# First raw-Bass version of a fused cross-attention and 16-expert gated FFN layer with hand-placed semaphores on five engines

A Trainium2 kernel in raw Bass, reviewed for correctness before it was run.

## The reference

~~~python
import numpy as np
import jax
import jax.numpy as jnp
def _softmax(x, axis=-1):
    return jax.nn.softmax(x, axis=axis)
def _gelu(x):
    return jax.nn.gelu(x, approximate=True)
def _silu(x):
    return jax.nn.silu(x)
def _sigmoid(x):
    return jax.nn.sigmoid(x)
def _layernorm(x, axis=-1, eps=1e-05):
    m = jnp.mean(x, axis=axis, keepdims=True)
    v = jnp.var(x, axis=axis, keepdims=True)
    return (x - m) / jnp.sqrt(v + eps)
def _scatter_add(tgt, idx, src, axis=0):
    return tgt.at[idx].add(src)
def _segment_sum(src, seg, n):
    return jax.ops.segment_sum(src, seg, n)
kernel_name = 'mk_xattn_ffn_d1_seqx_r8_edcace'
def setup_inputs(seed: int=0):
    np.random.seed(seed)
    _w = jnp.asarray
    def _rec_inputs():
        import jax
        import jax.numpy as jnp
        _rk = jax.random.key(seed)
        x = 7.22e-05 + 1 * jax.random.normal(jax.random.fold_in(_rk, 1), (2, 512, 128), jnp.float32)
        _lenS = 512 - jax.random.randint(jax.random.fold_in(_rk, 7), (2,), 0, max(1, 512 // 4) + 1, jnp.int32)
        _lenS2 = 32 - jax.random.randint(jax.random.fold_in(_rk, 8), (2,), 0, max(1, 32 // 4) + 1, jnp.int32)
        _ctx_768P = jax.random.normal(jax.random.fold_in(_rk, 11), (2, 16, 96), jnp.float32)
        _ctx_768c = jax.random.dirichlet(jax.random.fold_in(_rk, 511), 0.3 * jnp.ones((16,), jnp.float32), (2, 32))
        _ctx_768t = jnp.einsum('bsk,bkd->bsd', _ctx_768c, _ctx_768P)
        _ctx_768t = _ctx_768t * jax.lax.rsqrt(jnp.mean(jnp.square(_ctx_768t)) + 1e-12) * 0.953939
        ctx_768 = 2.09791e-05 + 1.00001 * (_ctx_768t + 0.3 * jax.random.normal(jax.random.fold_in(_rk, 611), (2, 32, 96), jnp.float32))
        return (x, ctx_768)
    x, ctx_768 = _rec_inputs()
    def _L0_xattn_setup():
        import jax, jax.numpy as jnp
        import numpy as np
        IN_DIM = 128
        CTX_DIM = 96
        NUM_HEADS = 16
        HEAD_DIM = IN_DIM // NUM_HEADS
        SCALE = 1.0 / float(np.sqrt(HEAD_DIM))
        key = jax.random.key(seed)
        ks = jax.random.split(key, 10)
        B, NQ, NKV = (8, 128, 64)
        s_in = 1.0 / float(np.sqrt(IN_DIM))
        s_ctx = 1.0 / float(np.sqrt(CTX_DIM))
        return {'x': jax.random.normal(ks[0], (B, NQ, IN_DIM), dtype=jnp.float32), 'context': jax.random.normal(ks[1], (B, NKV, CTX_DIM), dtype=jnp.float32), 'Wq': jax.random.normal(ks[2], (IN_DIM, IN_DIM), dtype=jnp.float32) * s_in, 'bq': jax.random.normal(ks[3], (IN_DIM,), dtype=jnp.float32) * 0.01, 'Wk': jax.random.normal(ks[4], (IN_DIM, CTX_DIM), dtype=jnp.float32) * s_ctx, 'bk': jax.random.normal(ks[5], (IN_DIM,), dtype=jnp.float32) * 0.01, 'Wv': jax.random.normal(ks[6], (IN_DIM, CTX_DIM), dtype=jnp.float32) * s_ctx, 'bv': jax.random.normal(ks[7], (IN_DIM,), dtype=jnp.float32) * 0.01, 'Wo': jax.random.normal(ks[8], (IN_DIM, IN_DIM), dtype=jnp.float32) * s_in, 'bo': jax.random.normal(ks[9], (IN_DIM,), dtype=jnp.float32) * 0.01}
    _L0_xattn_all = _L0_xattn_setup()
    _L0_xattn_in = {k: v for k, v in _L0_xattn_all.items() if k in ('Wq', 'bq', 'Wk', 'bk', 'Wv', 'bv', 'Wo', 'bo')}
    del _L0_xattn_all
    def _L0_ffn_setup():
        import jax, jax.numpy as jnp
        import numpy as np
        H = 128
        I = 128
        E = 16
        K = 4
        LIMIT = 7.0
        ALPHA = 1.702
        EPS = 1e-05
        key = jax.random.key(seed)
        ks = jax.random.split(key, 8)
        x = jax.random.normal(ks[0], (2, 64, H), dtype=jnp.float32)
        norm_scale = jnp.ones((H,), dtype=jnp.float32)
        wg = jax.random.normal(ks[1], (H, E), dtype=jnp.float32) * 0.02
        bg = jax.random.normal(ks[2], (E,), dtype=jnp.float32) * 0.02
        w1 = jax.random.normal(ks[3], (E, H, 2 * I), dtype=jnp.float32) * 0.02
        b1 = jax.random.normal(ks[4], (E, 2 * I), dtype=jnp.float32) * 0.02
        w2 = jax.random.normal(ks[5], (E, I, H), dtype=jnp.float32) * 0.02
        b2 = jax.random.normal(ks[6], (E, H), dtype=jnp.float32) * 0.02
        return {'x': x, 'norm_scale': norm_scale, 'wg': wg, 'bg': bg, 'w1': w1, 'b1': b1, 'w2': w2, 'b2': b2}
    _L0_ffn_all = _L0_ffn_setup()
    _L0_ffn_in = {k: v for k, v in _L0_ffn_all.items() if k in ('norm_scale', 'wg', 'bg', 'w1', 'b1', 'w2', 'b2')}
    del _L0_ffn_all
    return {'x': x, 'ctx_768': ctx_768, 'L0_xattn_Wq': _L0_xattn_in['Wq'], 'L0_xattn_bq': _L0_xattn_in['bq'], 'L0_xattn_Wk': _L0_xattn_in['Wk'], 'L0_xattn_bk': _L0_xattn_in['bk'], 'L0_xattn_Wv': _L0_xattn_in['Wv'], 'L0_xattn_bv': _L0_xattn_in['bv'], 'L0_xattn_Wo': _L0_xattn_in['Wo'], 'L0_xattn_bo': _L0_xattn_in['bo'], 'L0_ffn_norm_scale': _L0_ffn_in['norm_scale'], 'L0_ffn_wg': _L0_ffn_in['wg'], 'L0_ffn_bg': _L0_ffn_in['bg'], 'L0_ffn_w1': _L0_ffn_in['w1'], 'L0_ffn_b1': _L0_ffn_in['b1'], 'L0_ffn_w2': _L0_ffn_in['w2'], 'L0_ffn_b2': _L0_ffn_in['b2']}
def reference(x, ctx_768, L0_xattn_Wq, L0_xattn_bq, L0_xattn_Wk, L0_xattn_bk, L0_xattn_Wv, L0_xattn_bv, L0_xattn_Wo, L0_xattn_bo, L0_ffn_norm_scale, L0_ffn_wg, L0_ffn_bg, L0_ffn_w1, L0_ffn_b1, L0_ffn_w2, L0_ffn_b2):
    import jax
    import jax.numpy as jnp
    def _L0_xattn_ref(x, context, Wq, bq, Wk, bk, Wv, bv, Wo, bo):
        import jax, jax.numpy as jnp
        import numpy as np
        IN_DIM = 128
        CTX_DIM = 96
        NUM_HEADS = 16
        HEAD_DIM = IN_DIM // NUM_HEADS
        SCALE = 1.0 / float(np.sqrt(HEAD_DIM))
        q = x @ Wq.T + bq
        k = context @ Wk.T + bk
        v = context @ Wv.T + bv
        B, NQ, _ = q.shape
        NKV = k.shape[1]
        q = q.reshape(B, NQ, NUM_HEADS, HEAD_DIM)
        k = k.reshape(B, NKV, NUM_HEADS, HEAD_DIM)
        v = v.reshape(B, NKV, NUM_HEADS, HEAD_DIM)
        attn = jnp.einsum('bihd,bjhd->bhij', q, k) * SCALE
        attn = jax.nn.softmax(attn, axis=-1)
        out = jnp.einsum('bhij,bjhd->bihd', attn, v)
        out = out.reshape(B, NQ, IN_DIM)
        return out @ Wo.T + bo
    def _L0_ffn_ref(x, norm_scale, wg, bg, w1, b1, w2, b2):
        import jax, jax.numpy as jnp
        import numpy as np
        H = 128
        I = 128
        E = 16
        K = 4
        LIMIT = 7.0
        ALPHA = 1.702
        EPS = 1e-05
        shape = x.shape
        xf = x.reshape(-1, shape[-1])
        xn = xf * jax.lax.rsqrt(jnp.mean(xf * xf, axis=-1, keepdims=True) + EPS) * norm_scale
        logits = xn @ wg + bg
        vals, idx = jax.lax.top_k(logits, K)
        gates = jax.nn.softmax(vals, axis=-1)
        gate_full = jnp.einsum('tke,tk->te', jax.nn.one_hot(idx, E, dtype=gates.dtype), gates)
        h = jnp.einsum('th,ehd->etd', xn, w1) + b1[:, None, :]
        a = jnp.minimum(h[..., ::2], LIMIT)
        b = jnp.clip(h[..., 1::2], -LIMIT, LIMIT)
        s = a * jax.nn.sigmoid(ALPHA * a) * (b + 1.0)
        y = jnp.einsum('eti,eih->eth', s, w2) + b2[:, None, :]
        t = jnp.einsum('eth,te->th', y, gate_full)
        return x + t.reshape(shape)
    x = x + _L0_xattn_ref(_layernorm(x, axis=-1), ctx_768, L0_xattn_Wq, L0_xattn_bq, L0_xattn_Wk, L0_xattn_bk, L0_xattn_Wv, L0_xattn_bv, L0_xattn_Wo, L0_xattn_bo)
    x = x + _L0_ffn_ref(_layernorm(x, axis=-1), L0_ffn_norm_scale, L0_ffn_wg, L0_ffn_bg, L0_ffn_w1, L0_ffn_b1, L0_ffn_w2, L0_ffn_b2)
    return x
_drawn_inputs = setup_inputs
def setup_inputs(seed=0):
    import zlib
    import numpy as np
    out = dict(_drawn_inputs(seed))
    spreads = {'L0_ffn_norm_scale': (1.0, 0.6)}
    factors = {'L0_xattn_bq': 8.0,
     'L0_xattn_bk': 64.0,
     'L0_xattn_bv': 6.711,
     'L0_xattn_bo': 5.798,
     'L0_ffn_wg': 8.0,
     'L0_ffn_bg': 8.0,
     'L0_ffn_w1': 8.0,
     'L0_ffn_b1': 8.0,
     'L0_ffn_w2': 8.0,
     'L0_ffn_b2': 23.607}
    for name, (base, spread) in spreads.items():
        noise = np.random.default_rng([zlib.crc32(name.encode()), seed]).standard_normal(out[name].shape)
        drawn = base * np.exp(spread * noise) if base else spread * noise
        out[name] = jnp.asarray(drawn.astype(out[name].dtype))
    for name, factor in factors.items():
        out[name] = (out[name] * factor).astype(out[name].dtype)
    return out
~~~

## The kernel

A first version; none has passed the check yet.

The kernel computes LayerNorm, 16-head cross-attention, a second LayerNorm with RMS scaling, top-4 routing and all 16 gated experts for two sequences of 512 tokens, entirely on chip. Attention uses block-diagonal K and V so that all heads share wide matmuls, and a mask column supplies the softmax sums. The expert up-projections run as three FP32R products of split high and low parts; gates are broadcast through a three-way bf16 split, and the down-projections accumulate in two PSUM banks. The expert loop is software-pipelined over 32 (expert, batch) units, with weights double-buffered and the next expert's weights split on the Vector engine while the current one runs.

~~~python
import concourse.bass as bass
from concourse import mybir
from contextlib import ExitStack
FP32 = mybir.dt.float32
FP32R = mybir.dt.float32r
BF16 = mybir.dt.bfloat16
U32 = mybir.dt.uint32
ALU = mybir.AluOpType
ACT = mybir.ActivationFunctionType
AX = mybir.AxisListType
B = 2
T = 4
P = 128
N = T * P
D = 128
C = 96
KV = 32
H = 16
HD = D // H
G = 4
HG = H // G
VW = HD + 1
E = 16
I = 128
K = 4
TOP = 8
SCALE = 1.0 / float(HD) ** 0.5
EPS = 1e-5
LIMIT = 7.0
ALPHA = 1.702
GELU_AT_LIMIT = LIMIT / (1.0 + 2.718281828459045 ** (-ALPHA * LIMIT))
PACK = {}
_at = 0
for _name, _n in (("wqT", D), ("woT", D), ("ident", P), ("wg", E), ("head_mask", H), ("group_mask", HG),
                  ("iota", E), ("bq", 1), ("norm_scale", 1)):
    PACK[_name] = (_at, _at + _n)
    _at += _n
PACK_COLS = _at
CTX = {"wkT": (0, D), "wvT": (D, 2 * D), "ctxT": (2 * D, 2 * D + B * KV)}
CTX_COLS = 2 * D + B * KV
W1 = 2 * I
W2B = D + 2
WCOLS = W1 + W2B
def build(nc, x, pack, ctx, rows, b2, experts, out):
    st = ExitStack()
    with st:
        def sb(name, shape, dt=FP32):
            return st.enter_context(nc.sbuf_tensor(name, shape, dt))
        def sem(name):
            return st.enter_context(nc.semaphore(name))
        x_sb = sb("x_sb", [P, B, T, D])
        pk = sb("pk", [P, PACK_COLS])
        cx = sb("cx", [C + 1, CTX_COLS])
        row_sb = sb("row_sb", [P, D + E])
        b2_sb = sb("b2_sb", [E, D])
        w_sb = sb("w_sb", [P, E * WCOLS])
        def par(name):
            return pk[:, PACK[name][0]:PACK[name][1]]
        def cpar(name):
            return cx[:, CTX[name][0]:CTX[name][1]]
        ident = par("ident")
        half = sb("half", [P, T])
        ctx4 = sb("ctx4", [C + 1, B, G, KV])
        KT = sb("KT", [D, B, KV])
        KBD = sb("KBD", [D, B, H, KV])
        VBD = sb("VBD", [P, B, G, HG, VW])
        xb = sb("xb", [P, B, T, D])
        stats = sb("stats", [P, B, T, 6])
        mv = sb("mv", [P, B, T, 2])
        ve = sb("ve", [P, B, T])
        rstd = sb("rstd", [P, B, T])
        xl = sb("xl", [P, B, T, D])
        xlT = sb("xlT", [D, B, N])
        qT = sb("qT", [D, B, N])
        mx = sb("mx", [P, B, T, H])
        sd = sb("sd", [P, B, T, H * KV])
        pr = sb("pr", [P, B, T, H * KV])
        pT = sb("pT", [P, B, T, G * P])
        rs = sb("rs", [P, B, T, H])
        on = sb("on", [P, B, T, D])
        oT = sb("oT", [D, B, N])
        x1 = sb("x1", [P, B, T, D])
        stats2 = sb("stats2", [P, B, T, 6])
        mv2 = sb("mv2", [P, B, T, 2])
        ve2 = sb("ve2", [P, B, T])
        r1 = sb("r1", [P, B, T])
        msa = sb("msa", [P, B, T])
        msb = sb("msb", [P, B, T])
        msc = sb("msc", [P, B, T])
        r2 = sb("r2", [P, B, T])
        z = sb("z", [P, B, T, D])
        xn = sb("xn", [P, B, T, D])
        base = sb("base", [P, B, T, D])
        baseT = sb("baseT", [D, B, N])
        xnT = sb("xnT", [D, B, N])
        xh = sb("xh", [D, B, N], FP32R)
        xlo = sb("xlo", [D, B, N], FP32R)
        lg = sb("lg", [P, B, T, E])
        top = sb("top", [P, B, T, TOP])
        idx = sb("idx", [P, B, T, TOP], U32)
        idf = sb("idf", [P, B, T, K])
        td = sb("td", [P, B, T, K])
        te = sb("te", [P, B, T, K])
        ts = sb("ts", [P, B, T])
        tr = sb("tr", [P, B, T])
        gk = sb("gk", [P, B, T, K])
        oh = sb("oh", [P, B, T * K, E])
        og = sb("og", [P, B, T * K, E])
        gate = sb("gate", [P, B, T, E])
        gT = sb("gT", [E, B, N])
        ga = sb("ga", [E, B, N])
        gb = sb("gb", [E, B, N], BF16)
        g3 = sb("g3", [96, B, N], BF16)
        sel = sb("sel", [96, E, P], BF16)
        w1h = [sb(f"w1h{s}", [P, W1], FP32R) for s in range(2)]
        w1l = [sb(f"w1l{s}", [P, W1], FP32R) for s in range(2)]
        w2s = [sb(f"w2s{s}", [P, W2B]) for s in range(2)]
        b1p = [sb(f"b1p{s}", [P, 1]) for s in range(2)]
        NS = 4
        ge = [sb(f"ge{s}", [I, N]) for s in range(NS)]
        bt = [sb(f"bt{s}", [I, N]) for s in range(NS)]
        pg = [sb(f"pg{s}", [I, N]) for s in range(NS)]
        sg = [sb(f"sg{s}", [I, N]) for s in range(NS)]
        o_sb = sb("o_sb", [D, B, N])
        bank = [st.enter_context(nc.psum_tensor(f"bank{i}", [P, N], FP32)) for i in range(8)]
        SC = bank[2:6]
        PT = bank[6:8]
        s_pk = sem("s_pk"); s_x = sem("s_x"); s_cx = sem("s_cx"); s_rw = sem("s_rw"); s_b2 = sem("s_b2")
        s_w = [sem(f"s_w{i}") for i in range(4)]
        s_half = sem("s_half"); s_c4 = sem("s_c4"); s_kv = sem("s_kv"); s_ktb = sem("s_ktb")
        s_kbd = sem("s_kbd"); s_vbd = sem("s_vbd"); s_xb = sem("s_xb"); s_sel = sem("s_sel"); s_g3z = sem("s_g3z")
        s_st = sem("s_st"); s_mv = sem("s_mv"); s_ve = sem("s_ve"); s_rstd = sem("s_rstd"); s_xl = sem("s_xl")
        s_xlTp = sem("s_xlTp"); s_xlT = sem("s_xlT"); s_qp = sem("s_qp"); s_q = sem("s_q")
        s_sc = sem("s_sc"); s_mx = sem("s_mx"); s_sd = sem("s_sd"); s_pr = sem("s_pr")
        s_pTp = sem("s_pTp"); s_pT = sem("s_pT"); s_pv = sem("s_pv"); s_rs = sem("s_rs"); s_on = sem("s_on")
        s_oTp = sem("s_oTp"); s_oT = sem("s_oT"); s_wo = sem("s_wo"); s_x1 = sem("s_x1")
        s_st2 = sem("s_st2"); s_aggr2 = sem("s_aggr2"); s_mv2 = sem("s_mv2"); s_r1 = sem("s_r1"); s_r2 = sem("s_r2"); s_pl = sem("s_pl")
        s_z = sem("s_z"); s_xn = sem("s_xn"); s_base = sem("s_base")
        s_xnTp = sem("s_xnTp"); s_baseTp = sem("s_baseTp"); s_xnT = sem("s_xnT"); s_baseT = sem("s_baseT")
        s_xh = sem("s_xh"); s_xlo = sem("s_xlo"); s_lgp = sem("s_lgp"); s_lg = sem("s_lg")
        s_top = sem("s_top"); s_idx = sem("s_idx"); s_idf = sem("s_idf"); s_td = sem("s_td"); s_te = sem("s_te")
        s_ts = sem("s_ts"); s_tr = sem("s_tr"); s_gk = sem("s_gk"); s_oh = sem("s_oh"); s_og = sem("s_og")
        s_gate = sem("s_gate"); s_gTp = sem("s_gTp"); s_gT = sem("s_gT"); s_g1 = sem("s_g1"); s_ga = sem("s_ga")
        s_gb = sem("s_gb"); s_g2 = sem("s_g2"); s_gc = sem("s_gc")
        s_w1h = sem("s_w1h"); s_wp = sem("s_wp"); s_gp = sem("s_gp"); s_hb = sem("s_hb"); s_ha = sem("s_ha")
        s_ge = sem("s_ge"); s_bt = sem("s_bt"); s_pg = sem("s_pg"); s_sg = sem("s_sg"); s_dn = sem("s_dn")
        s_o = sem("s_o"); s_out = sem("s_out"); s_b2m = sem("s_b2m")
        UNITS = E * B
        block = st.enter_context(nc.Block())
        @block.sync
        def _(sp):
            for b in range(B):
                sp.dma_start(x_sb[:, b], x[b].rearrange("(p t) c -> p t c", t=T)).then_inc(s_x, 16)
                if b == 0:
                    sp.dma_start(pk[:], pack).then_inc(s_pk, 16)
            for i in range(4):
                n = E // 4 * WCOLS
                sp.dma_start(w_sb[:, i * n:(i + 1) * n], experts[:, i * n:(i + 1) * n]).then_inc(s_w[i], 16)
            for b in range(B):
                sp.wait_ge(s_o, b + 1)
                sp.dma_start(out[:, b], o_sb[:, b]).then_inc(s_out, 16)
            sp.wait_ge(s_out, 16 * B)
        @block.gpsimd
        def _(pool):
            nc.gpsimd.memset(half[:], -0.5).then_inc(s_half, 1)
            nc.gpsimd.memset(g3[:], 0.0).then_inc(s_g3z, 1)
            nc.gpsimd.memset(sel[:], 0.0).then_inc(s_g3z, 1)
            for b in range(B):
                pool.wait_ge(s_ve, b + 1)
                pool.wait_ge(s_half, 1)
                nc.gpsimd.tensor_tensor(rstd[:, b], ve[:, b], half[:], ALU.pow).then_inc(s_rstd, 1)
            pool.wait_ge(s_x, 16 * B)
            pool.wait_ge(s_rw, 32)
            for b in range(B):
                nc.gpsimd.tensor_tensor(xb[:, b], x_sb[:, b],
                                        row_sb[:, 0:D].unsqueeze(1).to_broadcast([P, T, D]),
                                        ALU.add).then_inc(s_xb, 1)
            pool.wait_ge(s_g3z, 2)
            for j in range(3):
                v = sel[32 * j:32 * j + E, :, :]
                nc.gpsimd.affine_select(out=v, in_=v, compare_op=ALU.not_equal, fill=1.0, base=0,
                                        pattern=[[-1, E], [0, P]], channel_multiplier=1).then_inc(s_sel, 1)
            for b in range(B):
                pool.wait_ge(s_mv2, b + 1)
                nc.gpsimd.tensor_tensor(r1[:, b], ve2[:, b], half[:], ALU.pow).then_inc(s_r1, 1)
                pool.wait_ge(s_r1, b + 1)
                nc.gpsimd.tensor_tensor(msa[:, b], r1[:, b], r1[:, b], ALU.mult).then_inc(s_pl, 1)
                pool.wait_ge(s_pl, 3 * b + 1)
                nc.gpsimd.tensor_tensor(msb[:, b], msa[:, b], mv2[:, b, :, 1], ALU.mult).then_inc(s_pl, 1)
                pool.wait_ge(s_pl, 3 * b + 2)
                nc.gpsimd.tensor_scalar(msc[:, b], msb[:, b], EPS, None, ALU.add).then_inc(s_pl, 1)
                pool.wait_ge(s_pl, 3 * b + 3)
                nc.gpsimd.tensor_tensor(r2[:, b], msc[:, b], half[:], ALU.pow).then_inc(s_r2, 1)
                pool.wait_ge(s_z, b + 1)
                nc.gpsimd.tensor_tensor(base[:, b], x1[:, b], z[:, b], ALU.add).then_inc(s_base, 1)
        def prepare(dve, e, s, first, count):
            if not first:
                dve.wait_ge(s_ha, (count - 1) * B)
                dve.wait_ge(s_dn, (count - 1) * B)
            w = w_sb[:, bass.ds(e * WCOLS, WCOLS)]
            nc.vector.tensor_copy(w1h[s][:], w[:, 0:W1]).then_inc(s_w1h, 1)
            nc.vector.tensor_copy(w2s[s][:], w[:, W1:WCOLS]).then_inc(s_wp, 1)
            nc.vector.tensor_scalar(b1p[s][:], w[:, W1 + D + 1:W1 + D + 2], 1.0, None, ALU.add).then_inc(s_wp, 1)
            dve.wait_ge(s_w1h, count + 1)
            nc.vector.tensor_tensor(w1l[s][:], w[:, 0:W1], w1h[s][:].bitcast(FP32), ALU.subtract).then_inc(s_wp, 1)
        @block.vector
        def _(dve):
            def moments(b):
                dve.wait_ge(s_x, 16 * (b + 1))
                for t in range(T):
                    nc.vector.bn_stats(stats[:, b, t], x_sb[:, b, t]).then_inc(s_st, 1)
                for t in range(T):
                    dve.wait_ge(s_st, b * T + t + 1)
                    nc.vector.bn_aggr(mv[:, b, t], stats[:, b, t]).then_inc(s_mv, 1)
                dve.wait_ge(s_mv, T * (b + 1))
                nc.vector.tensor_scalar(ve[:, b], mv[:, b, :, 1], EPS, None, ALU.add).then_inc(s_ve, 1)
            def normalise(b):
                dve.wait_ge(s_rstd, b + 1)
                for t in range(T):
                    nc.vector.tensor_scalar(xl[:, b, t], x_sb[:, b, t], mv[:, b, t, 0:1], rstd[:, b, t:t + 1],
                                            ALU.subtract, ALU.mult).then_inc(s_xl, 1)
            def softmax(b):
                def less(t):
                    dve.wait_ge(s_mx, b * T + t + 1)
                    nc.vector.tensor_tensor(sd[:, b, t].rearrange("p (h k) -> p h k", h=H),
                                            SC[t][:].rearrange("p (h k) -> p h k", h=H),
                                            mx[:, b, t].unsqueeze(2).to_broadcast([P, H, KV]),
                                            ALU.subtract).then_inc(s_sd, 1)
                for t in range(T):
                    dve.wait_ge(s_sc, b * T + t + 1)
                    nc.vector.tensor_reduce(mx[:, b, t], SC[t][:].rearrange("p (h k) -> p h k", h=H),
                                            AX.X, ALU.max).then_inc(s_mx, 1)
                    if t:
                        less(t - 1)
                less(T - 1)
            def divide(b):
                def by(t):
                    dve.wait_ge(s_rs, b * T + t + 1)
                    nc.vector.tensor_tensor(on[:, b, t].rearrange("p (h d) -> p h d", h=H),
                                            SC[t][:, 0:H * VW].rearrange("p (h d) -> p h d", h=H)[:, :, 0:HD],
                                            rs[:, b, t].unsqueeze(2).to_broadcast([P, H, HD]),
                                            ALU.mult).then_inc(s_on, 1)
                for t in range(T):
                    dve.wait_ge(s_pv, b * T + t + 1)
                    nc.vector.reciprocal(rs[:, b, t],
                                         SC[t][:, 0:H * VW].rearrange("p (h d) -> p h d", h=H)[:, :, HD]
                                         ).then_inc(s_rs, 1)
                    if t:
                        by(t - 1)
                by(T - 1)
            def residual(b):
                dve.wait_ge(s_wo, b + 1)
                dve.wait_ge(s_xb, b + 1)
                nc.vector.tensor_tensor(x1[:, b], bank[1][:].rearrange("p (t c) -> p t c", t=T), xb[:, b],
                                        ALU.add).then_inc(s_x1, 1)
                dve.wait_ge(s_x1, b + 1)
                for t in range(T):
                    nc.vector.bn_stats(stats2[:, b, t], x1[:, b, t]).then_inc(s_st2, 1)
                for t in range(T):
                    dve.wait_ge(s_st2, b * T + t + 1)
                    last = nc.vector.bn_aggr(mv2[:, b, t], stats2[:, b, t])
                    last.then_inc(s_aggr2, 1)
                dve.wait_ge(s_aggr2, T * (b + 1))
                nc.vector.tensor_scalar(ve2[:, b], mv2[:, b, :, 1], EPS, None, ALU.add).then_inc(s_mv2, 1)
            def renormalise(b):
                dve.wait_ge(s_r1, b + 1)
                for t in range(T):
                    last = nc.vector.tensor_scalar(z[:, b, t], x1[:, b, t], mv2[:, b, t, 0:1], r1[:, b, t:t + 1],
                                                   ALU.subtract, ALU.mult)
                last.then_inc(s_z, 1)
                dve.wait_ge(s_z, b + 1)
                dve.wait_ge(s_r2, b + 1)
                nc.vector.tensor_tensor(xn[:, b], z[:, b], r2[:, b].unsqueeze(2).to_broadcast([P, T, D]),
                                        ALU.mult).then_inc(s_xn, 1)
            def split_x(b):
                dve.wait_ge(s_xnT, b + 1)
                nc.vector.tensor_copy(xh[:, b], xnT[:, b]).then_inc(s_xh, 1)
                dve.wait_ge(s_xh, b + 1)
                nc.vector.tensor_tensor(xlo[:, b], xnT[:, b], xh[:, b].bitcast(FP32), ALU.subtract).then_inc(s_xlo, 1)
            def route(b):
                dve.wait_ge(s_lgp, b + 1)
                dve.wait_ge(s_rw, 32)
                nc.vector.tensor_tensor(lg[:, b], bank[6][:, 0:T * E].rearrange("p (t e) -> p t e", t=T),
                                        row_sb[:, D:D + E].unsqueeze(1).to_broadcast([P, T, E]),
                                        ALU.add).then_inc(s_lg, 1)
                dve.wait_ge(s_lg, b + 1)
                for t in range(T):
                    nc.vector.max(top[:, b, t], lg[:, b, t]).then_inc(s_top, 1)
                for t in range(T):
                    dve.wait_ge(s_top, b * T + t + 1)
                    nc.vector.max_index(idx[:, b, t], top[:, b, t], lg[:, b, t]).then_inc(s_idx, 1)
                nc.vector.tensor_tensor(td[:, b], top[:, b, :, 0:K], top[:, b, :, 0:1].to_broadcast([P, T, K]),
                                        ALU.subtract).then_inc(s_td, 1)
                dve.wait_ge(s_idx, T * (b + 1))
                nc.vector.tensor_copy(idf[:, b], idx[:, b, :, 0:K]).then_inc(s_idf, 1)
                dve.wait_ge(s_te, b + 1)
                nc.vector.tensor_reduce(ts[:, b], te[:, b], AX.X, ALU.add).then_inc(s_ts, 1)
                dve.wait_ge(s_idf, b + 1)
                nc.vector.tensor_tensor(oh[:, b], par("iota").unsqueeze(1).to_broadcast([P, T * K, E]),
                                        idf[:, b].rearrange("p t k -> p (t k)").unsqueeze(2).to_broadcast([P, T * K, E]),
                                        ALU.is_equal).then_inc(s_oh, 1)
                dve.wait_ge(s_ts, b + 1)
                nc.vector.reciprocal(tr[:, b], ts[:, b]).then_inc(s_tr, 1)
                dve.wait_ge(s_tr, b + 1)
                nc.vector.tensor_tensor(gk[:, b], te[:, b], tr[:, b].unsqueeze(2).to_broadcast([P, T, K]),
                                        ALU.mult).then_inc(s_gk, 1)
                dve.wait_ge(s_gk, b + 1)
                dve.wait_ge(s_oh, b + 1)
                nc.vector.tensor_tensor(og[:, b], oh[:, b],
                                        gk[:, b].rearrange("p t k -> p (t k)").unsqueeze(2).to_broadcast([P, T * K, E]),
                                        ALU.mult).then_inc(s_og, 1)
                dve.wait_ge(s_og, b + 1)
                nc.vector.tensor_reduce(gate[:, b], og[:, b].rearrange("p (t k) e -> p t e k", t=T),
                                        AX.X, ALU.add).then_inc(s_gate, 1)
            def split_gates(b):
                dve.wait_ge(s_gT, b + 1)
                dve.wait_ge(s_g3z, 1)
                nc.vector.tensor_copy(g3[0:E, b], gT[:, b]).then_inc(s_g1, 1)
                dve.wait_ge(s_g1, b + 1)
                nc.vector.tensor_tensor(ga[:, b], gT[:, b], g3[0:E, b], ALU.subtract).then_inc(s_ga, 1)
                dve.wait_ge(s_ga, b + 1)
                nc.vector.tensor_copy(gb[:, b], ga[:, b]).then_inc(s_gb, 1)
                nc.vector.tensor_copy(g3[32:32 + E, b], ga[:, b]).then_inc(s_g2, 1)
                dve.wait_ge(s_gb, b + 1)
                nc.vector.tensor_tensor(g3[64:64 + E, b], ga[:, b], gb[:, b], ALU.subtract).then_inc(s_gc, 1)
            moments(0)
            moments(1)
            normalise(0)
            dve.wait_ge(s_cx, 16)
            nc.vector.tensor_copy(ctx4[:], cpar("ctxT").rearrange("c (b k) -> c b k", b=B).unsqueeze(2)
                                  .to_broadcast([C + 1, B, G, KV])).then_inc(s_c4, 1)
            dve.wait_ge(s_kv, 1)
            nc.vector.tensor_copy(KT[:], bank[6][:, 0:B * KV].rearrange("p (b k) -> p b k", b=B)).then_inc(s_ktb, 1)
            dve.wait_ge(s_ktb, 1)
            dve.wait_ge(s_pk, 16)
            for b in range(B):
                nc.vector.tensor_tensor(KBD[:, b], KT[:, b].unsqueeze(1).to_broadcast([D, H, KV]),
                                        par("head_mask").unsqueeze(2).to_broadcast([D, H, KV]),
                                        ALU.mult).then_inc(s_kbd, 1)
            dve.wait_ge(s_kv, 2)
            for b in range(B):
                for g in range(G):
                    nc.vector.tensor_tensor(
                        VBD[:, b, g, :, 0:HD],
                        bank[7][:, b * D + g * 32:b * D + g * 32 + 32].rearrange("p (j d) -> p j d", d=HD),
                        par("group_mask").unsqueeze(2).to_broadcast([P, HG, HD]), ALU.mult).then_inc(s_vbd, 1)
                    nc.vector.tensor_copy(VBD[:, b, g, :, HD], par("group_mask")).then_inc(s_vbd, 1)
            normalise(1)
            softmax(0)
            divide(0)
            softmax(1)
            residual(0)
            renormalise(0)
            divide(1)
            split_x(0)
            route(0)
            residual(1)
            renormalise(1)
            split_gates(0)
            for e in range(2):
                dve.wait_ge(s_w[0], 16)
                prepare(dve, e, e, True, e)
            split_x(1)
            route(1)
            split_gates(1)
            def upper(u, j):
                dve.wait_ge(s_hb, u + 1)
                nc.vector.tensor_scalar(bt[j % NS][:], bank[2 + j % 2][:], b1p[(j // 2) % 2][:], LIMIT + 1.0,
                                        ALU.add, ALU.min).then_inc(s_bt, 1)
            def gated(u, j):
                dve.wait_ge(s_bt, u + 1)
                dve.wait_ge(s_gp, u + 1)
                nc.vector.scalar_tensor_tensor(pg[j % NS][:], bt[j % NS][:], 1.0 - LIMIT, bank[6 + j % 2][:],
                                               ALU.max, ALU.mult).then_inc(s_pg, 1)
            def product(u, j, first):
                dve.wait_ge(s_ge, u + 1)
                dve.wait_ge(s_pg, u + 1)
                if not first:
                    dve.wait_ge(s_dn, u - NS + 1)
                nc.vector.scalar_tensor_tensor(sg[j % NS][:], ge[j % NS][:], GELU_AT_LIMIT, pg[j % NS][:],
                                               ALU.min, ALU.mult).then_inc(s_sg, 1)
            upper(0, 0)
            gated(0, 0)
            for u in range(UNITS):
                if u + 1 < UNITS:
                    upper(u + 1, u + 1)
                product(u, u, u < NS)
                if u + 1 < UNITS:
                    gated(u + 1, u + 1)
                if u % 2 == 1 and 1 <= u // 2 < E - 1:
                    e = u // 2 + 1
                    if e % 4 == 0:
                        dve.wait_ge(s_w[e // 4], 16)
                    prepare(dve, e, e % 2, False, e)
            for b in range(B):
                dve.wait_ge(s_dn, UNITS - B + b + 1)
                dve.wait_ge(s_baseT, b + 1)
                nc.vector.tensor_tensor(o_sb[:, b], bank[b][:], baseT[:, b], ALU.add).then_inc(s_o, 1)
        @block.scalar
        def _(act):
            act.dma_start(cx[:], ctx).then_inc(s_cx, 16)
            act.dma_start(row_sb[:, 0:D], rows[0:D].partition_broadcast(P)).then_inc(s_rw, 16)
            act.dma_start(row_sb[:, D:D + E], rows[D:D + E].partition_broadcast(P)).then_inc(s_rw, 16)
            act.dma_start(b2_sb[:], b2).then_inc(s_b2, 16)
            def query(b):
                act.wait_ge(s_xlTp, b + 1)
                nc.scalar.copy(xlT[:, b], bank[0][:]).then_inc(s_xlT, 1)
                act.wait_ge(s_qp, b + 1)
                nc.scalar.activation(qT[:, b], bank[1][:], ACT.Identity, bias=par("bq")).then_inc(s_q, 1)
            def probs(b):
                def out_of_psum(t):
                    act.wait_ge(s_pTp, b * T + t + 1)
                    nc.scalar.copy(pT[:, b, t], PT[t % 2][:]).then_inc(s_pT, 1)
                for t in range(T):
                    act.wait_ge(s_sd, b * T + t + 1)
                    nc.scalar.activation(pr[:, b, t], sd[:, b, t], ACT.Exp, scale=SCALE).then_inc(s_pr, 1)
                    if t:
                        out_of_psum(t - 1)
                out_of_psum(T - 1)
            def output(b):
                act.wait_ge(s_oTp, b + 1)
                nc.scalar.copy(oT[:, b], bank[0][:]).then_inc(s_oT, 1)
            def inputs(b):
                act.wait_ge(s_xnTp, b + 1)
                nc.scalar.activation(xnT[:, b], bank[0][:], ACT.Copy, scale=par("norm_scale")).then_inc(s_xnT, 1)
                act.wait_ge(s_baseTp, b + 1)
                nc.scalar.copy(baseT[:, b], bank[1][:]).then_inc(s_baseT, 1)
            def gates(b):
                act.wait_ge(s_td, b + 1)
                nc.scalar.activation(te[:, b], td[:, b], ACT.Exp).then_inc(s_te, 1)
                act.wait_ge(s_gTp, b + 1)
                nc.scalar.copy(gT[:, b], bank[7][0:E, :]).then_inc(s_gT, 1)
            act.wait_ge(s_pk, 16)
            query(0)
            query(1)
            probs(0)
            output(0)
            probs(1)
            inputs(0)
            output(1)
            gates(0)
            inputs(1)
            gates(1)
            for u in range(UNITS):
                e = u // 2
                act.wait_ge(s_ha, u + 1)
                if u % 2 == 0:
                    act.wait_ge(s_wp, 3 * (e + 1))
                if u >= NS:
                    act.wait_ge(s_sg, u - NS + 1)
                nc.scalar.activation(ge[u % NS][:], bank[4 + u % 2][:], ACT.Gelu_apprx_sigmoid,
                                     bias=w2s[e % 2][:, D:D + 1]).then_inc(s_ge, 1)
        @block.tensor
        def _(pe):
            def project(b):
                for t in range(T):
                    pe.wait_ge(s_xl, b * T + t + 1)
                    if b and t == 0:
                        pe.wait_ge(s_xlT, b)
                    last = nc.tensor.transpose(bank[0][:, t * P:(t + 1) * P], xl[:, b, t], ident)
                last.then_inc(s_xlTp, 1)
                pe.wait_ge(s_xlT, b + 1)
                if b:
                    pe.wait_ge(s_q, b)
                nc.tensor.matmul(bank[1][:], par("wqT"), xlT[:, b], start=True, stop=True).then_inc(s_qp, 1)
            def scores(b):
                pe.wait_ge(s_q, b + 1)
                pe.wait_ge(s_kbd, b + 1)
                for t in range(T):
                    if b:
                        pe.wait_ge(s_on, (b - 1) * T + t + 1)
                    nc.tensor.matmul(SC[t][:], qT[:, b, t * P:(t + 1) * P], KBD[:, b].rearrange("p h k -> p (h k)"),
                                     start=True, stop=True).then_inc(s_sc, 1)
            def attend(b):
                pe.wait_ge(s_vbd, 2 * G * B)
                def values(t):
                    pe.wait_ge(s_pT, b * T + t + 1)
                    for g in range(G):
                        last = nc.tensor.matmul(SC[t][:, g * HG * VW:(g + 1) * HG * VW],
                                                pT[:, b, t, g * P:(g + 1) * P],
                                                VBD[:, b, g].rearrange("p j d -> p (j d)"), start=True, stop=True)
                    last.then_inc(s_pv, 1)
                for t in range(T):
                    pe.wait_ge(s_pr, b * T + t + 1)
                    if b * T + t >= 2:
                        pe.wait_ge(s_pT, b * T + t - 1)
                    for g in range(G):
                        last = nc.tensor.transpose(PT[t % 2][:, g * P:(g + 1) * P], pr[:, b, t, g * P:(g + 1) * P],
                                                   ident)
                    last.then_inc(s_pTp, 1)
                    if t:
                        values(t - 1)
                values(T - 1)
            def combine(b):
                for t in range(T):
                    pe.wait_ge(s_on, b * T + t + 1)
                    last = nc.tensor.transpose(bank[0][:, t * P:(t + 1) * P], on[:, b, t], ident)
                last.then_inc(s_oTp, 1)
                pe.wait_ge(s_oT, b + 1)
                for t in range(T):
                    last = nc.tensor.matmul(bank[1][:, t * P:(t + 1) * P], oT[:, b, t * P:(t + 1) * P], par("woT"),
                                            start=True, stop=True)
                last.then_inc(s_wo, 1)
            def ffn_inputs(b):
                pe.wait_ge(s_xn, b + 1)
                for t in range(T):
                    last = nc.tensor.transpose(bank[0][:, t * P:(t + 1) * P], xn[:, b, t], ident)
                last.then_inc(s_xnTp, 1)
                pe.wait_ge(s_base, b + 1)
                for t in range(T):
                    last = nc.tensor.transpose(bank[1][:, t * P:(t + 1) * P], base[:, b, t], ident)
                last.then_inc(s_baseTp, 1)
                pe.wait_ge(s_xnT, b + 1)
                if b:
                    pe.wait_ge(s_lg, b)
                for t in range(T):
                    last = nc.tensor.matmul(bank[6][:, t * E:(t + 1) * E], xnT[:, b, t * P:(t + 1) * P], par("wg"),
                                            start=True, stop=True)
                last.then_inc(s_lgp, 1)
            def gates(b):
                pe.wait_ge(s_gate, b + 1)
                if b:
                    pe.wait_ge(s_gT, b)
                for t in range(T):
                    last = nc.tensor.transpose(bank[7][0:E, t * P:(t + 1) * P], gate[:, b, t], ident)
                last.then_inc(s_gTp, 1)
            pe.wait_ge(s_pk, 16)
            pe.wait_ge(s_c4, 1)
            nc.tensor.matmul(bank[6][:, 0:B * KV], cpar("wkT"), cpar("ctxT"), start=True, stop=True).then_inc(s_kv, 1)
            for b in range(B):
                last = nc.tensor.matmul(bank[7][:, b * D:(b + 1) * D], ctx4[:, b].rearrange("c g k -> c (g k)"),
                                        cpar("wvT"), start=True, stop=True)
            last.then_inc(s_kv, 1)
            project(0)
            scores(0)
            project(1)
            attend(0)
            combine(0)
            scores(1)
            attend(1)
            pe.wait_ge(s_x1, 1)
            ffn_inputs(0)
            pe.wait_ge(s_xnT, 1)
            pe.wait_ge(s_baseT, 1)
            combine(1)
            gates(0)
            pe.wait_ge(s_x1, 2)
            pe.wait_ge(s_oT, 2)
            ffn_inputs(1)
            gates(1)
            pe.wait_ge(s_baseT, B)
            pe.wait_ge(s_xnT, B)
            pe.wait_ge(s_b2, 16)
            for b in range(B):
                pe.wait_ge(s_gT, b + 1)
                nc.tensor.matmul(bank[b][:], b2_sb[:], gT[:, b], start=True, stop=False, skip_group_check=True)
            def up(u):
                e, b = u // 2, u % 2
                j = u % 2
                if u < B:
                    pe.wait_ge(s_xlo, b + 1)
                    pe.wait_ge(s_g2, b + 1)
                    pe.wait_ge(s_gc, b + 1)
                    pe.wait_ge(s_sel, 3)
                if b == 0:
                    pe.wait_ge(s_wp, 3 * (e + 1))
                for half_, bk, sm, rel in ((1, bank[2 + j], s_hb, s_bt), (0, bank[4 + j], s_ha, s_ge)):
                    cols = slice(half_ * I, (half_ + 1) * I)
                    if u >= 2:
                        pe.wait_ge(rel, u - 1)
                    nc.tensor.matmul(bk[:], w1h[e % 2][:, cols], xh[:, b], start=True, stop=False)
                    nc.tensor.matmul(bk[:], w1h[e % 2][:, cols], xlo[:, b], start=False, stop=False)
                    nc.tensor.matmul(bk[:], w1l[e % 2][:, cols], xh[:, b], start=False, stop=True).then_inc(sm, 1)
                    if half_ == 1:
                        if u >= 2:
                            pe.wait_ge(s_pg, u - 1)
                        nc.tensor.matmul(bank[6 + j][:], sel[:, e], g3[:, b], start=True, stop=True).then_inc(s_gp, 1)
            def down(u):
                e, b = u // 2, u % 2
                pe.wait_ge(s_sg, u + 1)
                nc.tensor.matmul(bank[b][:], w2s[e % 2][:, 0:D], sg[u % NS][:], start=False,
                                 stop=(u >= UNITS - B), skip_group_check=True).then_inc(s_dn, 1)
            for u in range(UNITS + 2):
                if u < UNITS:
                    up(u)
                if u >= 2:
                    down(u - 2)
def kernel(x, ctx_768, L0_xattn_Wq, L0_xattn_bq, L0_xattn_Wk, L0_xattn_bk, L0_xattn_Wv, L0_xattn_bv,
           L0_xattn_Wo, L0_xattn_bo, L0_ffn_norm_scale, L0_ffn_wg, L0_ffn_bg, L0_ffn_w1, L0_ffn_b1,
           L0_ffn_w2, L0_ffn_b2):
    import numpy as np
    import concourse.bacc as bacc
    from concourse.bass_utils import run_bass_kernel_spmd
    a = [np.asarray(v) for v in (x, ctx_768, L0_xattn_Wq, L0_xattn_bq, L0_xattn_Wk, L0_xattn_bk, L0_xattn_Wv,
                                 L0_xattn_bv, L0_xattn_Wo, L0_xattn_bo, L0_ffn_norm_scale, L0_ffn_wg, L0_ffn_bg,
                                 L0_ffn_w1, L0_ffn_b1, L0_ffn_w2, L0_ffn_b2)]
    x, ctx, wq, bq, wk, bk, wv, bv, wo, bo, ns, wg, bg, w1, b1, w2, b2 = a
    f = np.float32
    p = np.arange(P)
    ident = np.eye(P, dtype=f)
    head_mask = (p[:, None] // HD == np.arange(H)[None]).astype(f)
    group_mask = (p[:, None] // KV == np.arange(HG)[None]).astype(f)
    iota = np.broadcast_to(np.arange(E, dtype=f), (P, E))
    pack = np.concatenate([wq.T, wo.T, ident, wg, head_mask, group_mask, iota, bq[:, None], ns[:, None]], axis=1)
    ctx_pack = np.concatenate([
        np.concatenate([wk.T, bk[None]], axis=0),
        np.concatenate([wv.T, bv[None]], axis=0),
        np.concatenate([ctx.reshape(B * KV, C).T, np.ones((1, B * KV), f)], axis=0)], axis=1)
    w1s = w1.reshape(E, D, I, 2).transpose(1, 0, 3, 2).reshape(D, E, 2 * I)
    b1s = b1.reshape(E, I, 2).transpose(1, 0, 2)
    experts = np.concatenate([w1s, w2.transpose(1, 0, 2), b1s], axis=2).reshape(P, E * WCOLS)
    rows = np.concatenate([bo, bg])
    arrays = {"x": x, "pack": pack, "ctx": ctx_pack, "rows": rows, "b2": b2, "experts": experts}
    arrays = {k: np.ascontiguousarray(v) for k, v in arrays.items()}
    nc = bacc.Bacc("TRN2", target_bir_lowering=False, num_devices=1)
    args = [nc.dram_tensor(f"in_{k}", v.shape, mybir.dt.from_np(v.dtype), kind="ExternalInput").ap()
            for k, v in arrays.items()]
    out = nc.dram_tensor("out", (D, B, N), FP32, kind="ExternalOutput").ap()
    build(nc, *args, out)
    r = run_bass_kernel_spmd(nc, [{f"in_{k}": v for k, v in arrays.items()}], core_ids=[0])
    got = r.results[0]["out"]
    return np.ascontiguousarray(got.reshape(D, B, T, P).transpose(1, 3, 2, 0).reshape(B, N, D))
~~~

## The check

The check is the build for the chip, then a run in the instruction-level simulator with its race detector on. The run must end, and the outputs must be finite and agree with the reference within bounds. The ways it can end:

A. it passes
B. a data race: two accesses to the same memory (SBUF, PSUM or DRAM) that nothing orders, a PSUM bank conflict among them
C. a semaphore race: a wait that different increments can meet, or an increment or clear that is not ordered with a wait and can change what the wait sees
D. deadlock or hang: instructions wait on each other for ever, whether the build finds the cycle, the simulator stops, or the run times out
E. NaN or inf turns up in an output or on the way
F. wrong values: finite, but they differ from the reference by more than the check allows
G. a read of memory that was never written or still holds another tile's data, or an access out of bounds
H. the build refuses the kernel: no space, an operand or instruction that the hardware rules do not allow, or a check of the builder such as low-precision accumulation
I. the chip stops the program with an error

## The review, before the run

**Expert pipeline (least trusted).** PE `up(u)` has `if b == 0: pe.wait_ge(s_wp, 3 * (e + 1))`. Each `prepare` raises `s_wp` by 3: w2s, b1p and w1l. Before the loop only experts 0 and 1 are prepared, so `s_wp` is 6.

In the Vector loop the order within trip u is `upper(u + 1)`, `product(u)`, `gated(u + 1)`, then `prepare` if `u % 2 == 1 and 1 <= u // 2 < E - 1`. Trip u=1 has `u // 2 == 0`, so it prepares nothing. Expert 2 is prepared at the end of trip u=3.

That trip begins with `upper(4, 4)`, which waits for `s_hb >= 5`. The fifth `s_hb` increment comes from PE `up(4)`. That is e=2, b=0, so it first needs `s_wp >= 9`, and the last three increments come only from `prepare(2)`, which stands behind `upper(4)` in the Vector stream.

PE waits for Vector and Vector waits for PE. ACT then stops on `s_ha >= 5`, and SP waits for `s_o`. Nothing else increments `s_wp` or `s_hb`. The one-unit lookahead of `upper` crosses the expert boundary before the weights exist.

**Shared DMA semaphore.** Both x loads increment `s_x` and may be in flight together. `moments(0)` waits for `16 * (b + 1)` = 16, a partial count. The Trainium skill's "DMA: Bandwidth & Descriptors" says mixed completions of two DMAs can fill such a count. If the detector does not treat one queue as FIFO, it reports this wait before the expert loop is reached. `s_rw` and `s_out` are waited at their full 32, and `s_w` has one semaphore per chunk, so those are safe.

**Closed by reading**
- Attention order across PE, ACT and DVE progresses. `scores(1)` needs `s_on` from `divide(0)`, `combine(0)` needs `s_oT` after `probs(0)`, and `divide(1)` precedes `split_x(0)`.
- Banks 0/1: each rewrite follows `s_xlT`, `s_q` (or later ACT order through `s_oT`), `s_x1`, `s_xnT` or `s_baseT`.
- Banks 2–5: `values(t)` follows `s_pT`, hence `s_pr` and `s_sd`. `scores(1)` waits for `s_on`.
- Banks 6/7: first reused after `s_vbd >= 16`, with 2·4·2 = 16 increments. The PT pair is guarded by `s_pT`, and gate broadcasts come after `s_gT >= 2`.
- Down accumulation: one `start=True` b2 matmul per bank, then `start=False` only, with the last read after `s_dn`.
- Weight-slot release: `(count - 1) * B` = 2e−2 for both `s_ha` and `s_dn` covers expert e−2 exactly.
- ge/bt/pg/sg with NS=4: guarded by `s_sg`, `s_dn` or Vector's own waits on `s_bt` and `s_pg`.
- Same-engine reads after writes have waits (`s_st`, `s_mx`, `s_rs`, `s_g1`, `s_gb`, `s_w1h`). b1p is ordered through `s_wp` and `s_hb`.
- `g3` and `sel` are zeroed in full before partial writes; no unwritten read.

**Space.** The SBUF tensors sum to about 212,480 bytes per partition, against about 208 KiB (about 212,800) usable. It fits with about 300 bytes to spare. PSUM uses exactly eight banks.

**Layout and numerics.** Token order p·4+t is undone on the host. Even and odd w1 columns are split correctly, and b1 sits at D and D+1. `min(gelu, GELU_AT_LIMIT)` equals clamping a at 7, since values below 7 give a smaller result. The bounds 8 and −6 are the clip plus 1. mean(z²) = var·r1² holds, and the residual is x1 + z + t. No numeric fault found.

**Operands.** VectorE takes at most one PSUM input each time. FP32R operands are written as FP32R. Less certain are Pool `pow`, `Gelu_apprx_sigmoid` and `affine_select` starting at partitions 32 and 64.

The hang follows from the counts alone. The earlier `s_x` report depends on how strictly the detector treats one DMA queue.

A 0.01, B 0.03, C 0.27, D 0.59, E 0.01, F 0.01, G 0.01, H 0.06, I 0.01

Forecast: D.

## The result

The version failed with a semaphore race.

~~~text
SemaphoreRace: DVE (I-116) waits for semaphore $101 s_x >= 16, which can be met by SP (I-52) (incremented it to 16) and also by SP (I-54) (incremented it to 32): on hardware the wait may pass after either.
~~~

## The repair

A later version passed the same check. Against the failing version:

~~~diff
--- before.py
+++ after.py
@@ -39,8 +39,7 @@
 CTX = {"wkT": (0, D), "wvT": (D, 2 * D), "ctxT": (2 * D, 2 * D + B * KV)}
 CTX_COLS = 2 * D + B * KV
 W1 = 2 * I
-W2B = D + 2
-WCOLS = W1 + W2B
+WCOLS = W1 + D + 2
 def build(nc, x, pack, ctx, rows, b2, experts, out):
     st = ExitStack()
     with st:
@@ -114,8 +113,8 @@
         sel = sb("sel", [96, E, P], BF16)
         w1h = [sb(f"w1h{s}", [P, W1], FP32R) for s in range(2)]
         w1l = [sb(f"w1l{s}", [P, W1], FP32R) for s in range(2)]
-        w2s = [sb(f"w2s{s}", [P, W2B]) for s in range(2)]
-        b1p = [sb(f"b1p{s}", [P, 1]) for s in range(2)]
+        w2s = [sb(f"w2s{s}", [P, D]) for s in range(2)]
+        b1p = sb("b1p", [P, E])
         NS = 4
         ge = [sb(f"ge{s}", [I, N]) for s in range(NS)]
         bt = [sb(f"bt{s}", [I, N]) for s in range(NS)]
@@ -125,8 +124,8 @@
         bank = [st.enter_context(nc.psum_tensor(f"bank{i}", [P, N], FP32)) for i in range(8)]
         SC = bank[2:6]
         PT = bank[6:8]
-        s_pk = sem("s_pk"); s_x = sem("s_x"); s_cx = sem("s_cx"); s_rw = sem("s_rw"); s_b2 = sem("s_b2")
-        s_w = [sem(f"s_w{i}") for i in range(4)]
+        s_pk = sem("s_pk"); s_xin = [sem(f"s_xin{b}") for b in range(B)]; s_cx = sem("s_cx"); s_rw = sem("s_rw"); s_b2 = sem("s_b2")
+        s_win = [sem(f"s_win{i}") for i in range(4)]
         s_half = sem("s_half"); s_c4 = sem("s_c4"); s_kv = sem("s_kv"); s_ktb = sem("s_ktb")
         s_kbd = sem("s_kbd"); s_vbd = sem("s_vbd"); s_xb = sem("s_xb"); s_sel = sem("s_sel"); s_g3z = sem("s_g3z")
         s_st = sem("s_st"); s_mv = sem("s_mv"); s_ve = sem("s_ve"); s_rstd = sem("s_rstd"); s_xl = sem("s_xl")
@@ -142,7 +141,7 @@
         s_ts = sem("s_ts"); s_tr = sem("s_tr"); s_gk = sem("s_gk"); s_oh = sem("s_oh"); s_og = sem("s_og")
         s_gate = sem("s_gate"); s_gTp = sem("s_gTp"); s_gT = sem("s_gT"); s_g1 = sem("s_g1"); s_ga = sem("s_ga")
         s_gb = sem("s_gb"); s_g2 = sem("s_g2"); s_gc = sem("s_gc")
-        s_w1h = sem("s_w1h"); s_wp = sem("s_wp"); s_gp = sem("s_gp"); s_hb = sem("s_hb"); s_ha = sem("s_ha")
+        s_w1h = sem("s_w1h"); s_w1l = sem("s_w1l"); s_w2 = sem("s_w2"); s_b1p = sem("s_b1p"); s_gp = sem("s_gp"); s_hb = sem("s_hb"); s_ha = sem("s_ha")
         s_ge = sem("s_ge"); s_bt = sem("s_bt"); s_pg = sem("s_pg"); s_sg = sem("s_sg"); s_dn = sem("s_dn")
         s_o = sem("s_o"); s_out = sem("s_out"); s_b2m = sem("s_b2m")
         UNITS = E * B
@@ -150,12 +149,12 @@
         @block.sync
         def _(sp):
             for b in range(B):
-                sp.dma_start(x_sb[:, b], x[b].rearrange("(p t) c -> p t c", t=T)).then_inc(s_x, 16)
+                sp.dma_start(x_sb[:, b], x[b].rearrange("(p t) c -> p t c", t=T)).then_inc(s_xin[b], 16)
                 if b == 0:
                     sp.dma_start(pk[:], pack).then_inc(s_pk, 16)
             for i in range(4):
                 n = E // 4 * WCOLS
-                sp.dma_start(w_sb[:, i * n:(i + 1) * n], experts[:, i * n:(i + 1) * n]).then_inc(s_w[i], 16)
+                sp.dma_start(w_sb[:, i * n:(i + 1) * n], experts[:, i * n:(i + 1) * n]).then_inc(s_win[i], 16)
             for b in range(B):
                 sp.wait_ge(s_o, b + 1)
                 sp.dma_start(out[:, b], o_sb[:, b]).then_inc(s_out, 16)
@@ -165,21 +164,22 @@
             nc.gpsimd.memset(half[:], -0.5).then_inc(s_half, 1)
             nc.gpsimd.memset(g3[:], 0.0).then_inc(s_g3z, 1)
             nc.gpsimd.memset(sel[:], 0.0).then_inc(s_g3z, 1)
-            for b in range(B):
-                pool.wait_ge(s_ve, b + 1)
-                pool.wait_ge(s_half, 1)
-                nc.gpsimd.tensor_tensor(rstd[:, b], ve[:, b], half[:], ALU.pow).then_inc(s_rstd, 1)
-            pool.wait_ge(s_x, 16 * B)
-            pool.wait_ge(s_rw, 32)
-            for b in range(B):
-                nc.gpsimd.tensor_tensor(xb[:, b], x_sb[:, b],
-                                        row_sb[:, 0:D].unsqueeze(1).to_broadcast([P, T, D]),
-                                        ALU.add).then_inc(s_xb, 1)
             pool.wait_ge(s_g3z, 2)
             for j in range(3):
                 v = sel[32 * j:32 * j + E, :, :]
                 nc.gpsimd.affine_select(out=v, in_=v, compare_op=ALU.not_equal, fill=1.0, base=0,
                                         pattern=[[-1, E], [0, P]], channel_multiplier=1).then_inc(s_sel, 1)
+                pool.wait_ge(s_sel, j + 1)
+            for b in range(B):
+                pool.wait_ge(s_ve, b + 1)
+                pool.wait_ge(s_half, 1)
+                nc.gpsimd.tensor_tensor(rstd[:, b], ve[:, b], half[:], ALU.pow).then_inc(s_rstd, 1)
+            pool.wait_ge(s_rw, 32)
+            for b in range(B):
+                pool.wait_ge(s_xin[b], 16)
+                nc.gpsimd.tensor_tensor(xb[:, b], x_sb[:, b],
+                                        row_sb[:, 0:D].unsqueeze(1).to_broadcast([P, T, D]),
+                                        ALU.add).then_inc(s_xb, 1)
             for b in range(B):
                 pool.wait_ge(s_mv2, b + 1)
                 nc.gpsimd.tensor_tensor(r1[:, b], ve2[:, b], half[:], ALU.pow).then_inc(s_r1, 1)
@@ -193,20 +193,24 @@
                 nc.gpsimd.tensor_tensor(r2[:, b], msc[:, b], half[:], ALU.pow).then_inc(s_r2, 1)
                 pool.wait_ge(s_z, b + 1)
                 nc.gpsimd.tensor_tensor(base[:, b], x1[:, b], z[:, b], ALU.add).then_inc(s_base, 1)
-        def prepare(dve, e, s, first, count):
-            if not first:
-                dve.wait_ge(s_ha, (count - 1) * B)
-                dve.wait_ge(s_dn, (count - 1) * B)
-            w = w_sb[:, bass.ds(e * WCOLS, WCOLS)]
-            nc.vector.tensor_copy(w1h[s][:], w[:, 0:W1]).then_inc(s_w1h, 1)
-            nc.vector.tensor_copy(w2s[s][:], w[:, W1:WCOLS]).then_inc(s_wp, 1)
-            nc.vector.tensor_scalar(b1p[s][:], w[:, W1 + D + 1:W1 + D + 2], 1.0, None, ALU.add).then_inc(s_wp, 1)
-            dve.wait_ge(s_w1h, count + 1)
-            nc.vector.tensor_tensor(w1l[s][:], w[:, 0:W1], w1h[s][:].bitcast(FP32), ALU.subtract).then_inc(s_wp, 1)
+        def weights(e):
+            return w_sb[:, e * WCOLS:(e + 1) * WCOLS]
+        def prepare_w1(dve, e):
+            dve.wait_ge(s_win[e // 4], 16)
+            if e >= 2:
+                dve.wait_ge(s_ha, (e - 1) * B)
+            nc.vector.tensor_copy(w1h[e % 2][:], weights(e)[:, 0:W1]).then_inc(s_w1h, 1)
+            dve.wait_ge(s_w1h, e + 1)
+            nc.vector.tensor_tensor(w1l[e % 2][:], weights(e)[:, 0:W1], w1h[e % 2][:].bitcast(FP32),
+                                    ALU.subtract).then_inc(s_w1l, 1)
+        def prepare_w2(dve, e):
+            if e >= 2:
+                dve.wait_ge(s_dn, (e - 1) * B)
+            nc.vector.tensor_copy(w2s[e % 2][:], weights(e)[:, W1:W1 + D]).then_inc(s_w2, 1)
         @block.vector
         def _(dve):
             def moments(b):
-                dve.wait_ge(s_x, 16 * (b + 1))
+                dve.wait_ge(s_xin[b], 16)
                 for t in range(T):
                     nc.vector.bn_stats(stats[:, b, t], x_sb[:, b, t]).then_inc(s_st, 1)
                 for t in range(T):
@@ -358,14 +362,20 @@
             renormalise(1)
             split_gates(0)
             for e in range(2):
-                dve.wait_ge(s_w[0], 16)
-                prepare(dve, e, e, True, e)
+                prepare_w1(dve, e)
+                prepare_w2(dve, e)
+            for i in range(4):
+                dve.wait_ge(s_win[i], 16)
+            nc.vector.tensor_scalar(b1p[:], w_sb[:].rearrange("p (e c) -> p e c", e=E)[:, :, WCOLS - 1], 1.0, None,
+                                    ALU.add).then_inc(s_b1p, 1)
             split_x(1)
             route(1)
             split_gates(1)
             def upper(u, j):
                 dve.wait_ge(s_hb, u + 1)
-                nc.vector.tensor_scalar(bt[j % NS][:], bank[2 + j % 2][:], b1p[(j // 2) % 2][:], LIMIT + 1.0,
+                if u == 0:
+                    dve.wait_ge(s_b1p, 1)
+                nc.vector.tensor_scalar(bt[j % NS][:], bank[2 + j % 2][:], b1p[:, u // 2:u // 2 + 1], LIMIT + 1.0,
                                         ALU.add, ALU.min).then_inc(s_bt, 1)
             def gated(u, j):
                 dve.wait_ge(s_bt, u + 1)
@@ -387,11 +397,10 @@
                 product(u, u, u < NS)
                 if u + 1 < UNITS:
                     gated(u + 1, u + 1)
-                if u % 2 == 1 and 1 <= u // 2 < E - 1:
-                    e = u // 2 + 1
-                    if e % 4 == 0:
-                        dve.wait_ge(s_w[e // 4], 16)
-                    prepare(dve, e, e % 2, False, e)
+                if u % 2 == 1 and (u + 3) // 2 < E:
+                    prepare_w1(dve, (u + 3) // 2)
+                if u % 2 == 1 and 2 <= (u + 1) // 2 < E:
+                    prepare_w2(dve, (u + 1) // 2)
             for b in range(B):
                 dve.wait_ge(s_dn, UNITS - B + b + 1)
                 dve.wait_ge(s_baseT, b + 1)
@@ -444,12 +453,12 @@
             for u in range(UNITS):
                 e = u // 2
                 act.wait_ge(s_ha, u + 1)
-                if u % 2 == 0:
-                    act.wait_ge(s_wp, 3 * (e + 1))
+                if u % 8 == 0:
+                    act.wait_ge(s_win[e // 4], 16)
                 if u >= NS:
                     act.wait_ge(s_sg, u - NS + 1)
                 nc.scalar.activation(ge[u % NS][:], bank[4 + u % 2][:], ACT.Gelu_apprx_sigmoid,
-                                     bias=w2s[e % 2][:, D:D + 1]).then_inc(s_ge, 1)
+                                     bias=weights(e)[:, W1 + D:W1 + D + 1]).then_inc(s_ge, 1)
         @block.tensor
         def _(pe):
             def project(b):
@@ -563,7 +572,7 @@
                     pe.wait_ge(s_gc, b + 1)
                     pe.wait_ge(s_sel, 3)
                 if b == 0:
-                    pe.wait_ge(s_wp, 3 * (e + 1))
+                    pe.wait_ge(s_w1l, e + 1)
                 for half_, bk, sm, rel in ((1, bank[2 + j], s_hb, s_bt), (0, bank[4 + j], s_ha, s_ge)):
                     cols = slice(half_ * I, (half_ + 1) * I)
                     if u >= 2:
@@ -578,6 +587,8 @@
             def down(u):
                 e, b = u // 2, u % 2
                 pe.wait_ge(s_sg, u + 1)
+                if b == 0:
+                    pe.wait_ge(s_w2, e + 1)
                 nc.tensor.matmul(bank[b][:], w2s[e % 2][:, 0:D], sg[u % NS][:], start=False,
                                  stop=(u >= UNITS - B), skip_group_check=True).then_inc(s_dn, 1)
             for u in range(UNITS + 2):
~~~

## Which parts matter

Each of these was run through the same check:

- only the part of the repair at lines 42 to 118 (from `W2B = D + 2`) of the failing version: was refused by the build ("AssertionError: tensor_copy free size mismatch: AP[0] has 128 elements per partition, AP[1] has 130 elements per partition /   line 618, in kernel: build(nc, *args, out) /   line 205, in build: @block.vector")
- the repair without its part at lines 42 to 118 (from `W2B = D + 2`) of the failing version: was refused by the build ("AssertionError: tensor_copy free size mismatch: AP[0] has 130 elements per partition, AP[1] has 128 elements per partition /   line 631, in kernel: build(nc, *args, out) /   line 211, in build: @block.vector")

## Why

**The fault.** Both input loads raise one semaphore. On the sync engine the loop over `b` issues `sp.dma_start(x_sb[:, b], x[b].rearrange("(p t) c -> p t c", t=T)).then_inc(s_x, 16)` twice. The load of `pk` sits between the two, and nothing waits between them. On the Vector engine `moments(b)` opens with `dve.wait_ge(s_x, 16 * (b + 1))`.

**The message.**
- Only the call `moments(0)` waits for 16. `moments(1)` and the Pool line `pool.wait_ge(s_x, 16 * B)` both wait for 32. I-116 is therefore the wait in `moments(0)`.
- I-52, which took the count to 16, is the load of trip b=0. I-54, which took it to 32, is the load of trip b=1.
- A completion adds up to 16 in steps, one per DMA engine. Both loads may be in flight, so a count of 16 can be made from increments of either. The wait is meant to say that `x_sb[:, 0]` has landed, and it does not say that.
- A wait for 32 has no such choice, because it needs both increments in full. `s_rw` is used that way (two loads, waits at 32), and so is `s_out`. The repaired version keeps both and passes.

**What removes it.** `s_xin = [sem(f"s_xin{b}") for b in range(B)]`, with `.then_inc(s_xin[b], 16)` on the load, `dve.wait_ge(s_xin[b], 16)` in `moments` and `pool.wait_ge(s_xin[b], 16)` before each `xb` add. Each wait now takes the full count of exactly one DMA. This cures the missing order; it does not hide it. `s_w` to `s_win` is a renaming, since the chunks already had one semaphore each.

**A second fault the repair also removes.** In the Vector stream, trip u=3 runs `upper(u + 1, u + 1)` first, and this waits for `s_hb >= 5`. The code that prepares expert 2 comes later in the same trip. On PE, `up(4)` first waits for `s_wp >= 9` and only afterwards issues the matmul that raises `s_hb` to 5. Before that trip `s_wp` is 6, three increments for each of experts 0 and 1. By this count Vector waits for PE, and PE waits for a line further down the Vector stream.

No run shows the hang, because the race was reported instead. The repair splits `prepare`. `prepare_w1(dve, (u + 3) // 2)` handles expert 2 at the end of trip u=1, before `upper(4)`. PE waits on `s_w1l`, and the w2 copy has its own `s_w2`, taken only in `down`.

**What has nothing to do with the message.** The wider `b1p`, the narrower `w2s`, the gelu bias read straight from `w_sb`, the earlier `affine_select` calls and the wait between them do not touch `s_x`. Whether the check needs any of them is not shown.

**What the partial runs decide.** The lines 42 to 118 alone, and the repair without them, were both refused for a `tensor_copy` of 128 elements against 130. They show only that the width of `w2s` and the copy into it must change together. Neither build reached the race detector, so they say nothing about the race or the hang. Changing only `s_x` to `s_xin` (not run) should remove this message, and by the count above the hang would then remain.

## On a chip

Yes, it could do harm: one DMA engine may finish its share of both loads while another still owes part of `x_sb[:, 0]`, and `bn_stats` would then read stale bytes without any error. This rests on the Trainium skill's "DMA: Bandwidth & Descriptors", which reports stale partitions on trn2 when two DMAs in flight share a semaphore. The `pk` load between the two may make it rarer, but it orders nothing; no chip run of this kernel is shown.

## The review in hindsight

The review named the cause but chose another letter. Under "Shared DMA semaphore" it picked out `moments(0)`, the count of 16 and the mixed completions, then gave C 0.27 and forecast D.

The step that went wrong is "If the detector does not treat one queue as FIFO, it reports this wait before the expert loop is reached." It left open whether the detector would take one queue to order the two completions. For the chip, the skill page it cited had closed that: completion is not FIFO per issuing engine, and an intermediate value does not tell which bytes have landed. With no wait on SP between the two loads, the partial wait was a fault in the code and not a matter of strictness.

The question was also which failure comes first. `moments(0)` is the first call in the Vector stream, and the hang lies in trip u=3 of the expert loop, far behind it. The review saw this order and still put the later fault first.

Its hang trace holds by count (6 increments against a wait for 9), and the repair reorders exactly that place, though no run shows the hang. Its clearance of the full-count waits on `s_rw` and `s_out` is borne out: the repaired version keeps them and passes.

## What to carry to other kernels

For every semaphore that a DMA raises, list all the DMAs that raise it and may be in flight together. A wait for less than their full sum does not say which one has landed, even when one queue issued them all in order. Give each load that is waited for separately its own semaphore; a wait for the whole sum may share one, as `s_rw` does here. When a kernel that the build accepts holds both a race and a hang, and the instruction streams reach the race before the hang, forecast the race.
